# Vision transformer layer: patch embedding, attention, routed expert MLPs, layer norm

A Trainium2 kernel in raw Bass, and a series of changes to it. Each change is traced through the code, then its result is given.

`attention` runs eight groups of 256 tokens through patch embedding, Q/K/V projection, masked softmax, output projection, layer norm and router logits. `experts` then takes 16 experts by four blocks of 512 tokens through a two-layer GELU network whose outputs are normalised, weighted and added into `acc`. Many matmul operands are split into a high and a low part (`XH` and `XL`, or the planes of `w1p`), and `pack_high` and `pack_low` make most of the weight planes. Each engine has its own instruction stream, and counting semaphores such as `s_ph`, `s_w1p`, `s_ln` and `s_y` order producers and consumers. Expert weights and the `p_y` accumulators alternate between two buffers, and each of the two functions opens and closes its own block.

## The inputs

The reference program's inputs, by name, type and shape:

~~~text
x: float32 [128, 3, 64, 64]
L0_tok_W: float32 [768, 192]
L0_attn_w_q: float32 [192, 768]
L0_attn_w_k: float32 [192, 768]
L0_attn_w_v: float32 [192, 768]
L0_attn_w_o: float32 [768, 192]
L0_attn_b_o: float32 [192]
L0_ffn_gate_w: float32 [192, 16]
L0_ffn_gate_b: float32 [16]
L0_ffn_fc1_w: float32 [16, 192, 384]
L0_ffn_fc1_b: float32 [16, 384]
L0_ffn_ln_w: float32 [16, 384]
L0_ffn_ln_b: float32 [16, 384]
L0_ffn_fc2_w: float32 [16, 384, 192]
L0_ffn_fc2_b: float32 [16, 192]
~~~

## The kernel

This version passes the check below. Parts that the changes do not touch are left out, as marked.

~~~python
from contextlib import ExitStack
import concourse.bass as bass
from concourse import mybir
F32 = mybir.dt.float32
F32R = mybir.dt.float32r
ALU = mybir.AluOpType
ACT = mybir.ActivationFunctionType
AX = mybir.AxisListType
P = 128
H = 64
PATCH = 16
IMAGES, CHANNELS, SIDE = 128, 3, 64
SEQ = (SIDE // PATCH) ** 2
TOK = IMAGES * SEQ
NT = TOK // P
KC = CHANNELS * PATCH * PATCH // P
D = 192
DB = D - P
HEADS, DH = 12, 64
INNER = HEADS * DH
IC = INNER // P
SCALE = 1.0 / 8.0
MASKED = -1e30
E = 16
F = 384
FC = F // P
SHARED, ROUTE = 1, 3
NEG_INF = -1e9
EPS = 1e-5
GT = 2
GTOK = GT * P
NG = NT // GT
ST = 4
STOK = ST * P
NQ = NT // ST
STEPS = E * NQ
YW = 256
CW = D + 2
SUMG, SUMSQ = D, D + 2
ITEMS = 2 * FC + 2 * GT
NQK = 2 * IC // 2
EVACS = IC // 2 + 2 * (IC // 2) + 2 * GT
C_ID, C_MASK, C_ONES, C_EYE, C_ROW, C_HALF, C_QUAD, C_FOLD, C_END = 0, 128, 160, 288, 432, 440, 456, 464, 592
def need(eng, sem, count):
    if not (isinstance(count, int) and count <= 0):
        eng.wait_ge(sem, count)
def held(eng, sem, count):
    need(eng, sem, count)
    eng.nop(nofuse=True)
def pairs(eng, n, body):
    for k in (0, 1):
        body(k, k)
    with eng.Fori(1, n // 2 - 1) as turn:
        for k in (0, 1):
            body(turn * 2 + k, k)
    for k in (n - 2, n - 1):
        body(k, k % 2)
def stack_terms(w, xh, xl):
    return [(w[:, 0, :], xh[:, 0, :]), (w[:, 0, :], xl[:, 0, :]), (w[:, 1, :], xh[:, 0, :]),
            (w[:, 2, :], xh[:, 1, :]), (w[:, 3, :], xl[:, 1, :])]
def pack_high(copy, w, raw):
    copy(w[:, 0, :], raw[:, 0, :])
    copy(w[0:H, 2, :], raw[0:H, 1, :])
    return copy(w[H:P, 3, :], raw[H:P, 1, :])
def pack_low(eng, w, raw):
    eng.tensor_tensor(w[:, 1, :], raw[:, 0, :], w[:, 0, :].bitcast(F32), ALU.subtract)
    eng.tensor_tensor(w[H:P, 2, :], raw[H:P, 1, :], w[H:P, 3, :].bitcast(F32), ALU.subtract)
    return eng.tensor_tensor(w[0:H, 3, :], raw[0:H, 1, :], w[0:H, 2, :].bitcast(F32), ALU.subtract)
def hidden_chunk(pe, bank, w1p, XH, XL, f, q):
    cols = slice(q * STOK, (q + 1) * STOK)
    terms = stack_terms(w1p[:, :, f * P:(f + 1) * P], XH[:, :, cols], XL[:, :, cols])
    for k, (w, x) in enumerate(terms):
        mm = pe.matmul(bank[:, :], w, x, start=(k == 0), stop=(k == len(terms) - 1))
    return mm
def attention(nc, ins, consts, gate_pack, XH, XL, acc, logit, crep, lnb, lnw, fb1, wbuf, w1p0, w2raw, p_h, s_g1):
    with ExitStack() as ctx:
        def sb(name, shape, dt=F32):
            return ctx.enter_context(nc.sbuf_tensor(name, shape, dt))
        def ps(name, shape):
            return ctx.enter_context(nc.psum_tensor(name, shape, F32))
        def sem(name):
            return ctx.enter_context(nc.semaphore(name))
        xin = [sb(f"xin{b}", [P, GT, KC, P]) for b in range(2)]
        tokw = sb("tokw", [P, KC, D])
        wraw = [wbuf[:, :].rearrange("p (c n) -> p c n", c=2)] + \
            [acc[:, j * NT // 2:(j + 1) * NT // 2, :].rearrange("p t d -> p (t d)").rearrange("p (c n) -> p c n", c=2)
             for j in range(2)]
        strip = [sb(f"strip{k}", [P, P]) for k in range(2)]
        logitT = sb("logitT", [E, GTOK])
        gateb = sb("gateb", [P, E])
        graw = sb("graw", [P, 2, E])
        wqkv = sb("wqkv", [P, 4, 3 * INNER], F32R)
        wo = sb("wo", [P, IC, D])
# ... lines 94 to 146 left out
        s_o = sem("s_o")
        s_ln = sem("s_ln")
        s_ve = sem("s_ve")
        s_rstd = sem("s_rstd")
# ... lines 151 to 155 left out
        s_lg = sem("s_lg")
        s_lgc = sem("s_lgc")
        s_lgt = sem("s_lgt")
        s_logit = sem("s_logit")
        s_fb2 = sem("s_fb2")
        s_lnb = sem("s_lnb")
        s_w2 = [sem(f"s_w2{k}") for k in range(2)]
        s_weigh = sem("s_weigh")
        s_cr = sem("s_cr")
        s_crep = sem("s_crep")
        s_w1 = sem("s_w1pre")
        s_small = sem("s_small1")
        block = ctx.enter_context(nc.Block())
        @block.sync
        def _(sp):
            def load_tile(g, b, t):
                sp.dma_start(xin[b][:, t, :, :], ins["patches"][bass.ds(g * GT + t, 1), :, :, :]
                             .rearrange("o p c n -> (o p) c n")).then_inc(s_x[b][t], 16)
            def load_x(g, b):
                need(sp, s_e, g - 1)
                for t in range(GT):
                    load_tile(g, b, t)
            def load_w2(g):
                need(sp, s_cr, 2 * g)
                for k in range(2):
                    sp.dma_start(w2raw[k][:, :, :], ins["fc2_w"][bass.ds(2 * g + k, 1), :, :, :]
                                 .rearrange("o p c n -> (o p) c n")).then_inc(s_w2[k], 16)
            load_tile(0, 0, 0)
            sp.dma_start(tokw[:, :, :], ins["tok_w"]).then_inc(s_tokw, 16)
            load_tile(0, 0, 1)
            sp.dma_start(wraw[0], ins["w_qkv"][0]).then_inc(s_wraw[0], 16)
            sp.dma_start(consts[:, :], ins["consts"]).then_inc(s_const, 16)
            sp.dma_start(wraw[1], ins["w_qkv"][1]).then_inc(s_wraw[1], 16)
            sp.dma_start(wraw[2], ins["w_qkv"][2]).then_inc(s_wraw[2], 16)
            sp.dma_start(bo[:, :], ins["b_o"].to_broadcast([P, D])).then_inc(s_bo, 16)
            sp.dma_start(graw[:, :, :], ins["gate_w"]).then_inc(s_graw, 16)
            load_x(1, 1)
            sp.dma_start(lnb[:, :, :], ins["ln_b"]).then_inc(s_lnb, 16)
            load_w2(0)
            sp.dma_start(wo[:, :, :], ins["w_o"]).then_inc(s_wo, 16)
            sp.dma_start(gateb[:, :], ins["gate_b"].to_broadcast([P, E])).then_inc(s_gateb, 16)
            sp.dma_start(crep[:, :], ins["fc2_b"]).then_inc(s_fb2, 16)
            sp.dma_start(lnw[:, :, :], ins["ln_w"]).then_inc(s_small, 16)
            for k in range(2):
# ... lines 200 to 215 left out
        def _(pool):
# ... lines 217 to 221 left out
            def norm_group(g):
                held(pool, s_ln, 3 * GT * (g + 1))
                pool.tensor_scalar(vareps[:, :], meanvar[:, :, 1], EPS, None, ALU.add).then_inc(s_ve, 1)
                need(pool, s_ve, g + 1)
                need(pool, s_x1, g)
# ... lines 227 to 229 left out
            def weigh(g):
                for k in range(2):
                    count = 4 * (2 * g + k)
                    held(pool, s_cr, 2 * g + k - 1)
                    pool.tensor_tensor(strip[k][:, :], consts[:, bass.ds(C_EYE + E - 2 * g - k, P)],
                                       consts[:, C_ONES:C_ONES + P], ALU.mult).then_inc(s_weigh, 1)
                    held(pool, s_w2[k], 16 * (g + 1))
                    w = w2raw[k]
# ... lines 238 to 240 left out
                    for c in (1, 2):
                        need(pool, s_weigh, count + 1 + c)
                        pool.tensor_tensor(w[:, 0, :], w[:, 0, :], w[:, c, :], ALU.add).then_inc(s_weigh, 1)
            pool.wait_ge(s_lnb, 16)
            weigh(0)
# ... lines 246 to 252 left out
        def _(act):
            def copy_row(g):
                need(act, s_e, g + 1)
                need(act, s_t0, g)
                need(act, s_res, g)
                rows = p_row[:, 0:GT * D].rearrange("p (t d) -> p t d", t=GT)
                act.copy(h0row[:, :, 0:D], rows)
                act.copy(h0row[:, :, D:D + DB], rows[:, :, P:D]).then_inc(s_row, 1)
            def high0(g, b):
                need(act, s_t0, g + 1)
                act.copy(h0hi[b][:, :, :], p_row[:, :].rearrange("p (c n) -> p c n", c=2)).then_inc(s_hi0, 1)
            def high1(g):
                need(act, s_t1, g + 1)
                act.copy(XH[:, :, bass.ds(g * GTOK, GTOK)],
                         p_row[:, :].rearrange("p (c n) -> p c n", c=2)).then_inc(s_hi1, 1)
            def copy_qkv(g, b, item):
# ... lines 269 to 279 left out
                else:
                    t, part = (item - IC) // 2, (item - IC) % 2
                    act.copy(v[b][:, t, part * F:part * F + F], bank[:, 0:F]).then_inc(s_qevac, 1)
            def exps(g, t):
                need(act, s_soft, 6 * (GT * g + t) + 3)
                act.activation(probs[:, :, :], probs[:, :, :], ACT.Exp).then_inc(s_exp, 1)
            def copy_ot(g, t):
                need(act, s_av, GT * g + t + 1)
                act.copy(oT[t][:, :, :], p_o[:, 0:INNER].rearrange("p (c n) -> p c n", c=IC)).then_inc(s_ot, 1)
            def copy_logits(g):
                need(act, s_lg, g + 1)
                need(act, s_lgt, g)
                act.copy(logitT[:, :], p_lg[0:E, 0:GTOK]).then_inc(s_lgc, 1)
            copy_row(0)
            high0(0, 0)
# ... lines 295 to 297 left out
            def body(g, b):
                nxt = not (isinstance(g, int) and g == NG - 1)
                if nxt:
                    copy_row(g + 1)
                    high0(g + 1, 1 - b)
                if nxt:
                    exps(g, 0)
                    for item in range(IC // 2 + 1):
                        copy_qkv(g + 1, 1 - b, item)
                exps(g, 1)
                copy_ot(g, 0)
                if nxt:
                    for item in range(IC // 2 + 1, IC + 2):
                        copy_qkv(g + 1, 1 - b, item)
                copy_ot(g, 1)
                if not (isinstance(g, int) and g == 0):
                    high1(g - 1)
                if nxt:
                    copy_qkv(g + 1, 1 - b, IC + 2)
                if isinstance(g, int) and g == NG - 2:
                    exps(g + 1, 0)
                if nxt:
                    copy_qkv(g + 1, 1 - b, IC + 3)
                if not (isinstance(g, int) and g == 0):
                    copy_logits(g - 1)
# ... lines 323 to 326 left out
        def _(dve):
            def residual(g):
                need(dve, s_row, g + 1)
                dve.tensor_tensor(acc[:, bass.ds(g * GT, GT), :], h0row[:, :, 0:D],
                                  bo[:, :].unsqueeze(1).to_broadcast([P, GT, D]), ALU.add).then_inc(s_res, 1)
            def low0(g, b):
                need(dve, s_hi0, g + 1)
                dve.tensor_tensor(h0lo[b][:, :, :], p_row[:, :].rearrange("p (c n) -> p c n", c=2),
                                  h0hi[b][:, :, :].bitcast(F32), ALU.subtract).then_inc(s_lo0, 1)
            def low1(g):
                need(dve, s_hi1, g + 1)
                cols = bass.ds(g * GTOK, GTOK)
                dve.tensor_tensor(XL[:, :, cols], p_row[:, :].rearrange("p (c n) -> p c n", c=2),
                                  XH[:, :, cols].bitcast(F32), ALU.subtract).then_inc(s_lo1, 1)
            def shift(g, t):
                n = GT * g + t
                need(dve, s_sc, n + 1)
                need(dve, s_pt, n)
                dve.scalar_tensor_tensor(out=probs[:, :, :], in0=p_sc[:, :, :], scalar=SCALE,
                                         in1=mask.unsqueeze(1).to_broadcast([P, HEADS, 32]),
                                         op0=ALU.mult, op1=ALU.add).then_inc(s_soft, 1)
                need(dve, s_soft, 6 * n + 1)
                dve.tensor_reduce(smax[:, :], probs[:, :, :], AX.X, ALU.max).then_inc(s_soft, 1)
                need(dve, s_soft, 6 * n + 2)
                dve.tensor_tensor(probs[:, :, :], probs[:, :, :],
                                  smax[:, :].unsqueeze(2).to_broadcast([P, HEADS, 32]), ALU.subtract) \
                   .then_inc(s_soft, 1)
            def normalise(g, t):
                n = GT * g + t
                need(dve, s_exp, n + 1)
                dve.tensor_reduce(ssum[:, :], probs[:, :, :], AX.X, ALU.add).then_inc(s_soft, 1)
                need(dve, s_soft, 6 * n + 4)
                dve.reciprocal(srec[:, :], ssum[:, :]).then_inc(s_soft, 1)
                need(dve, s_soft, 6 * n + 5)
                dve.tensor_tensor(probs[:, :, :], probs[:, :, :],
                                  srec[:, :].unsqueeze(2).to_broadcast([P, HEADS, 32]), ALU.mult) \
                   .then_inc(s_soft, 1)
                need(dve, s_soft, 6 * n + 6)
                need(dve, s_av, n - 1)
                for q in range(4):
                    rows = slice(32 * q, 32 * q + 32)
                    last = dve.transpose(pT[t][rows, :, 32 * q:32 * q + 32], probs[rows, :, :])
                last.then_inc(s_pt, 1)
            def add_residual(g, t):
                n = GT * g + t
                need(dve, s_o, n + 1)
                dve.tensor_tensor(z[t][:, :], p_o[:, 0:D],
                                  acc[:, bass.ds(g * GT + t, 1), :].rearrange("p o d -> p (o d)"), ALU.add) \
                   .then_inc(s_ln, 1)
                need(dve, s_ln, 3 * n + 1)
                dve.bn_stats(stats[:, t, :], z[t][:, :]).then_inc(s_ln, 1)
                held(dve, s_ln, 3 * n + 2)
                dve.bn_aggr(meanvar[:, t, :], stats[:, t, :]).then_inc(s_ln, 1)
            def norm_rows(g):
                need(dve, s_rstd, g + 1)
                need(dve, s_t1, g)
                need(dve, s_acc, g)
                for t in range(GT):
                    for cols, part in ((slice(0, D), z[t][:, :]), (slice(D, D + DB), z[t][:, P:D])):
                        last = dve.tensor_scalar(x1row[:, t, cols], part, meanvar[:, t, 0:1], rstd[:, t:t + 1],
                                                 ALU.subtract, ALU.mult)
                last.then_inc(s_x1, 1)
            def add_gate(g):
                need(dve, s_lgt, g + 1)
                dve.tensor_tensor(logit[:, bass.ds(g * GT, GT), :],
                                  p_lg[:, GTOK:GTOK + GT * E].rearrange("p (t e) -> p t e", t=GT),
                                  gateb[:, :].unsqueeze(1).to_broadcast([P, GT, E]), ALU.add) \
                   .then_inc(s_logit, 1)
            for j in range(3):
                w = wqkv[:, :, j * INNER:(j + 1) * INNER]
                dve.wait_ge(s_wraw[j], 16)
                pack_high(dve.tensor_copy, w, wraw[j]).then_inc(s_packh, 1)
                if j == 1:
                    low0(0, 0)
                dve.wait_ge(s_packh, j + 1)
                pack_low(dve, w, wraw[j]).then_inc(s_packl, 1)
            dve.wait_ge(s_const, 16)
            dve.wait_ge(s_bo, 16)
            residual(0)
            dve.wait_ge(s_graw, 16)
            pack_high(dve.tensor_copy, gate_pack, graw).then_inc(s_packh, 1)
            dve.wait_ge(s_packh, 4)
            pack_low(dve, gate_pack, graw).then_inc(s_packl, 1)
            dve.wait_ge(s_gateb, 16)
            dve.wait_ge(s_zero, 4 + GT)
            def body(g, b):
                nxt = not (isinstance(g, int) and g == NG - 1)
                if nxt:
                    shift(g, 0)
                    low0(g + 1, 1 - b)
                    normalise(g, 0)
                shift(g, 1)
                if nxt:
                    residual(g + 1)
                if not (isinstance(g, int) and g <= 1):
                    add_gate(g - 2)
                normalise(g, 1)
                add_residual(g, 0)
                if isinstance(g, int) and g == NG - 2:
                    dve.wait_ge(s_w1, 16)
                    w1raw0 = wbuf[:, 0:2 * F].rearrange("p (c n) -> p c n", c=2)
                    pack_high(dve.tensor_copy, w1p0, w1raw0).then_inc(s_packh, 1)
                    dve.wait_ge(s_packh, 5)
                    pack_low(dve, w1p0, w1raw0).then_inc(s_packl, 1)
                if not (isinstance(g, int) and g == 0):
                    low1(g - 1)
                if isinstance(g, int) and g == NG - 2:
                    shift(g + 1, 0)
                add_residual(g, 1)
                if isinstance(g, int) and g == NG - 2:
                    normalise(g + 1, 0)
                norm_rows(g)
            pairs(dve, NG, body)
            add_gate(NG - 2)
            dve.wait_ge(s_fb2, 16)
            dve.wait_ge(s_cr, E)
            dve.tensor_tensor(crep[:, :], p_cr[:, 0:D], crep[:, :], ALU.add).then_inc(s_crep, 1)
            low1(NG - 1)
            add_gate(NG - 1)
        @block.tensor
        def _(pe):
            def embed(g, b):
                need(pe, s_hi0, g)
                need(pe, s_lo0, g)
                if not isinstance(g, int) or g >= 3:
                    pe.wait_ge(s_hi1, g - 2)
# ... lines 453 to 459 left out
            def turn_rows(rows):
                for c in range(2):
                    for t in range(GT):
                        mm = pe.transpose(p_row[:, (c * GT + t) * P:(c * GT + t + 1) * P],
                                          rows[:, t, c * P:(c + 1) * P], ident)
                return mm
            def transpose0(g):
                need(pe, s_row, g + 1)
                turn_rows(h0row).then_inc(s_t0, 1)
            def transpose1(g):
                need(pe, s_x1, g + 1)
                after = min(g + 3, NG) if isinstance(g, int) else g + 3
                need(pe, s_hi0, after)
                need(pe, s_lo0, after)
                need(pe, s_hi1, g)
                need(pe, s_lo1, g)
                turn_rows(x1row).then_inc(s_t1, 1)
# ... lines 477 to 518 left out
            def project(g, t):
                need(pe, s_ot, GT * g + t + 1)
                for c in range(IC):
                    mm = pe.matmul(p_o[:, 0:D], oT[t][:, c, :], wo[:, c, :], start=(c == 0), stop=(c == IC - 1))
                mm.then_inc(s_o, 1)
            def router(g):
                need(pe, s_hi1, g + 1)
                need(pe, s_lo1, g + 1)
                need(pe, s_logit, g)
                cols = bass.ds(g * GTOK, GTOK)
                terms = stack_terms(gate_pack, XH[:, :, cols], XL[:, :, cols])
                for k, (w, x) in enumerate(terms):
                    mm = pe.matmul(p_lg[0:E, 0:GTOK], w, x, start=(k == 0), stop=(k == len(terms) - 1))
                mm.then_inc(s_lg, 1)
            def turn_logits(g):
                held(pe, s_lgc, g + 1)
                for t in range(GT):
                    mm = pe.transpose(p_lg[:, GTOK + t * E:GTOK + (t + 1) * E], logitT[:, t * P:(t + 1) * P],
                                      ident[0:E, 0:E])
                mm.then_inc(s_lgt, 1)
            def constant_rows(g, k):
                need(pe, s_weigh, 4 * (2 * g + k + 1))
                first, last = (isinstance(g, int) and g == n and k == m for n, m in ((0, 0), (NG - 1, 1)))
                mm = pe.matmul(p_cr[:, 0:D], strip[k][:, :], w2raw[k][:, 0, :], start=first, stop=last,
                               skip_group_check=True)
                mm.then_inc(s_cr, 1)
            def first_hidden(f):
# ... lines 546 to 550 left out
                pe.wait_ge(s_packl, 5)
                hidden_chunk(pe, p_h[f], w1p0, XH, XL, f, 0).then_inc(s_g1, 1)
            pe.wait_ge(s_tokw, 16)
            embed(0, 0)
            pe.wait_ge(s_const, 16)
            transpose0(0)
            for item in range(ITEMS):
                pe.wait_ge(s_packl, min(3, 1 + item // (IC // 2)))
                qkv(0, 0, item)
            pe.wait_ge(s_zero, 4 + GT)
            pe.wait_ge(s_wo, 16)
            def body(g, b):
                nxt = not (isinstance(g, int) and g == NG - 1)
                if nxt:
                    embed(g + 1, 1 - b)
                if not (isinstance(g, int) and g <= 1):
                    turn_logits(g - 2)
                if nxt:
                    score(g, b, 0)
                    transpose0(g + 1)
                constant_rows(g, 0)
                score(g, b, 1)
                constant_rows(g, 1)
                if not nxt:
                    first_hidden(0)
                    first_hidden(1)
                if nxt:
                    for item in range(IC // 2 + 1):
                        qkv(g + 1, 1 - b, item)
                attend(g, b, 0)
                if not nxt:
                    first_hidden(2)
                if nxt:
                    for item in range(IC // 2 + 1, IC):
                        qkv(g + 1, 1 - b, item)
                project(g, 0)
                if nxt:
                    for item in range(IC, IC + 2):
                        qkv(g + 1, 1 - b, item)
                attend(g, b, 1)
                if not (isinstance(g, int) and g == 0):
                    transpose1(g - 1)
                if nxt:
                    qkv(g + 1, 1 - b, IC + 2)
                if isinstance(g, int) and g == NG - 2:
                    score(g + 1, 1 - b, 0)
                project(g, 1)
                if nxt:
                    qkv(g + 1, 1 - b, IC + 3)
                if not (isinstance(g, int) and g == 0):
                    router(g - 1)
            pairs(pe, NG, body)
            turn_logits(NG - 2)
            transpose1(NG - 1)
            router(NG - 1)
            turn_logits(NG - 1)
def experts(nc, ins, consts, XH, XL, acc, logit, crep, lnw, fb1, wbuf, w1p0, w2raw, p_h, s_g1, out):
    with ExitStack() as ctx:
        def sb(name, shape, dt=F32):
            return ctx.enter_context(nc.sbuf_tensor(name, shape, dt))
        def ps(name, shape):
            return ctx.enter_context(nc.psum_tensor(name, shape, F32))
        def sem(name):
            return ctx.enter_context(nc.semaphore(name))
        w1raw = [wbuf[:, b * 2 * F:(b + 1) * 2 * F].rearrange("p (c n) -> p c n", c=2) for b in range(2)]
        w1p = [w1p0, sb("w1p1", [P, 4, F], F32R)]
        w2s = sb("w2s", [P, FC, D])
        w2t = sb("w2t", [P, D])
# ... lines 619 to 655 left out
        p_w = ps("p_w", [P, 512])
        p_y = [ps(f"p_y{b}", [P, ST, YW]) for b in range(2)]
        ident = consts[:, C_ID:C_ID + P]
        ones = consts[:, C_ONES:C_ONES + P]
        rowmask = consts[:, C_ROW:C_ROW + 8]
        half = consts[:, C_HALF:C_HALF + NT]
        quad = consts[:, C_QUAD:C_QUAD + 8]
        s_w1 = [sem(f"s_w1raw{b}") for b in range(2)]
        s_b1 = [sem(f"s_b1{b}") for b in range(2)]
        s_w2 = [sem(f"s_w2raw{b}") for b in range(2)]
        s_ph = sem("s_ph")
        s_w1p = sem("s_w1p")
        s_wlow = sem("s_wlow")
        s_w2s = sem("s_w2s")
        s_mean = sem("s_mean")
        s_cen = sem("s_cen")
        s_chi = sem("s_chi")
        s_cp = sem("s_cp")
        s_pad = sem("s_pad")
        s_r = sem("s_r")
        s_rexp = sem("s_rexp")
        s_crow = sem("s_crow")
# ... lines 678 to 704 left out
            def load_bias(e, b):
                need(sp, s_gelu, FC * NQ * (e - 1))
                sp.dma_start(fb1[b][:, :], ins["fc1_b"][bass.ds(e, 1), :, :].rearrange("o p c -> (o p) c")) \
                   .then_inc(s_b1[b], 16)
# ... lines 709 to 727 left out
        def _(pool):
            def scale_w2(e, b):
# ... lines 730 to 734 left out
                need(pool, s_w2s, 3 * e + 1)
                pool.tensor_tensor(w2t[:, :], w2s[:, 0, :], w2s[:, 1, :], ALU.add).then_inc(s_w2s, 1)
                need(pool, s_w2s, 3 * e + 2)
                pool.tensor_tensor(w2t[:, :], w2t[:, :], w2s[:, 2, :], ALU.add).then_inc(s_w2s, 1)
            def sum_squares(i, b):
                need(pool, s_sq, i + 1)
                need(pool, s_sqs, i)
                pool.tensor_tensor(sq01[:, :], sq[:, 0, :], sq[:, 1, :], ALU.add).then_inc(s_sq01, 1)
                need(pool, s_sq01, i + 1)
                need(pool, s_sqt, i - 1)
                pool.tensor_tensor(sqsum[b][:, :], sq01[:, :], sq[:, 2, :], ALU.add).then_inc(s_sqs, 1)
            def factors(i, b, expert, q):
                need(pool, s_sums, 3 * i + 3)
                pool.tensor_tensor(sumg2[:, :], sums[b][:, :], sums[b][:, :], ALU.mult).then_inc(s_v, 1)
                need(pool, s_v, 4 * i + 1)
                pool.tensor_tensor(varn[:, :], sqn[b][:, :], sumg2[:, :], ALU.subtract).then_inc(s_v, 1)
                held(pool, s_v, 4 * i + 2)
                pool.tensor_scalar(vare[:, :], varn[:, :], 0.0, EPS * F * F, ALU.max, ALU.add).then_inc(s_v, 1)
                need(pool, s_v, 4 * i + 3)
                pool.tensor_tensor(rn[:, :], vare[:, :], half[:, 0:ST], ALU.pow).then_inc(s_v, 1)
# ... lines 755 to 759 left out
            def final_deviation(q):
                tiles = slice(q * ST, (q + 1) * ST)
                pool.wait_ge(s_fa, (q + 1) * ST)
                pool.tensor_scalar(ve2[:, tiles], mv2[:, tiles, 1], EPS, None, ALU.add).then_inc(s_fp, 1)
                pool.wait_ge(s_fp, 2 * q + 1)
                pool.tensor_tensor(rs2[:, tiles], ve2[:, tiles], half[:, 0:ST], ALU.pow).then_inc(s_fp, 1)
            scale_w2(0, 0)
            for b in range(2):
                pool.memset(c_hi[b][:, :, D:D + 1].bitcast(F32), 1.0)
                pool.memset(c_hi[b][:, :, D + 1:CW].bitcast(F32), 0.0)
                last = pool.memset(c_lo[b][:, :, D:CW].bitcast(F32), 0.0)
            last.then_inc(s_pad, 1)
            pool.tensor_tensor(crows[:, :, :], crep[:, :].unsqueeze(1).to_broadcast([P, 8, D]),
                               rowmask.unsqueeze(2).to_broadcast([P, 8, D]), ALU.mult).then_inc(s_crow, 1)
            pool.wait_ge(s_ph, 1)
            w, raw = w1p[1], w1raw[1]
            for k, (low, whole, high) in enumerate(((w[:, 1, :], raw[:, 0, :], w[:, 0, :]),
                                                    (w[H:P, 2, :], raw[H:P, 1, :], w[H:P, 3, :]),
                                                    (w[0:H, 3, :], raw[0:H, 1, :], w[0:H, 2, :]))):
                need(pool, s_wlow, k)
                pool.tensor_tensor(low, whole, high.bitcast(F32), ALU.subtract).then_inc(s_wlow if k < 2 else s_w1p, 1)
            def body(e, b):
                last = isinstance(e, int) and e == E - 1
                for q in range(NQ):
                    i = e * NQ + q
                    sum_squares(i, q % 2)
                    if isinstance(e, int) and i == 1:
                        pool.wait_ge(s_r, R_COMBN)
                    if not (isinstance(e, int) and i == 0):
                        factors(i - 1, (q + 1) % 2, e if q else e - 1, (q - 1) % NQ)
                    if q == 0 and not last:
                        scale_w2(e + 1, 1 - b)
                    if last and q >= 2:
                        final_deviation(q - 2)
# ... lines 794 to 798 left out
        def _(act):
            def gelus(i, b, e_b):
                for f in range(FC):
# ... lines 802 to 804 left out
                        need(act, s_sq, i - 1)
                    act.activation(g[b][:, f, :], p_h[f][:, :], ACT.Gelu, bias=fb1[e_b][:, f:f + 1]) \
                       .then_inc(s_gelu, 1)
                    need(act, s_gelu, FC * i + f + 1)
                    if f == 0:
                        need(act, s_y, i - 1)
                    act.copy(g_hi[b][:, f, :], g[b][:, f, :]).then_inc(s_hi, 1)
                need(act, s_sqs, i)
                act.activation(sq[:, :, :], g[b][:, :, :], ACT.Square).then_inc(s_sq, 1)
            pack_high(act.copy, w1p[1], w1raw[1]).then_inc(s_ph, 1)
            act.wait_ge(s_r, 3)
            act.activation(prob[:, :, 0:E], logit[:, :, :], ACT.Exp).then_inc(s_rexp, 1)
            def body(e, b):
                need(act, s_b1[b], 16 * ((e - b) // 2))
                for q in range(NQ):
                    gelus(e * NQ + q, q % 2, b)
            pairs(act, E, body)
            for t in range(NT - 2):
                act.wait_ge(s_shift, t // ST + 1)
                act.activation(res[:, t, :], acc[:, t, :], ACT.Identity, bias=shift2[:, t:t + 1],
                               scale=rs2[:, t:t + 1]).then_inc(s_res, 1)
        @block.vector
        def _(dve):
            def pack_w1(e, b):
                need(dve, s_w1[b], 16 * ((e - b) // 2))
                need(dve, s_g1, FC * NQ * (e - 1))
                pack_high(dve.tensor_copy, w1p[b], w1raw[b]).then_inc(s_ph, 1)
                need(dve, s_ph, e)
                pack_low(dve, w1p[b], w1raw[b]).then_inc(s_w1p, 1)
            def pack_w2(e, b):
                need(dve, s_mean, e + 1)
                dve.scalar_tensor_tensor(out=w2c[:, :, :], in0=p_w[:, 0:D].unsqueeze(1).to_broadcast([P, FC, D]),
                                         scalar=-1.0 / F, in1=w2s[:, :, :], op0=ALU.mult, op1=ALU.add) \
                   .then_inc(s_cen, 1)
                need(dve, s_cen, e + 1)
                need(dve, s_y, NQ * (e - 1))
                dve.tensor_copy(c_hi[b][:, :, 0:D], w2c[:, :, :]).then_inc(s_chi, 1)
                need(dve, s_chi, e + 1)
                dve.tensor_tensor(c_lo[b][:, :, 0:D], w2c[:, :, :], c_hi[b][:, :, 0:D].bitcast(F32),
                                  ALU.subtract).then_inc(s_cp, 1)
            def split(i, b, f):
                need(dve, s_hi, FC * i + f + 1)
                if f == 0:
                    need(dve, s_y, i - 1)
                dve.tensor_tensor(g_lo[b][:, f, :], g[b][:, f, :], g_hi[b][:, f, :].bitcast(F32),
                                  ALU.subtract).then_inc(s_lo, 1)
            def fold_squares(i, b):
                need(dve, s_sqs, i + 1)
                need(dve, s_sqq, 3 * i)
                need(dve, s_y, i - 1)
                dve.transpose(sqT[:, :], sqsum[b][:, :]).then_inc(s_sqt, 1)
                need(dve, s_sqt, i + 1)
                dve.tensor_reduce(sqq[:, :], sqT[:, :].rearrange("p (n k) -> p n k", k=32), AX.X, ALU.add) \
                   .then_inc(s_sqq, 1)
                need(dve, s_sqq, 3 * i + 1)
                dve.tensor_copy(sqp[b][:, :, 0], sqq[:, :]).then_inc(s_sqq, 1)
                need(dve, s_sqq, 3 * i + 2)
                dve.tensor_tensor(sqp[b][:, :, 1], sqq[:, :], sqp[b][:, :, 0].bitcast(F32), ALU.subtract) \
                   .then_inc(s_sqq, 1)
            def copy_sums(i, b):
                need(dve, s_y, i + 1)
                need(dve, s_v, 4 * (i - 2) + 2)
                dve.tensor_copy(sums[b][:, :], p_y[b][:, :, SUMG]).then_inc(s_sums, 1)
                need(dve, s_sums, 3 * (i - 1) + 3)
                dve.tensor_tensor(sqm[:, :, :], p_y[b][:, 0, SUMSQ:SUMSQ + STOK // 16]
                                  .rearrange("p (t k) -> p t k", k=8),
                                  quad.unsqueeze(1).to_broadcast([P, ST, 8]), ALU.mult).then_inc(s_sums, 1)
                need(dve, s_sums, 3 * i + 2)
                dve.tensor_reduce(sqn[b][:, :], sqm[:, :, :], AX.X, ALU.add).then_inc(s_sums, 1)
            def add_out(i, b, q):
                need(dve, s_scale, i + 1)
# ... lines 876 to 882 left out
            def r(ins):
                step[0] += 1
                ins.then_inc(s_r, 1)
                dve.wait_ge(s_r, step[0])
            def router_logits():
                dve.tensor_copy(fold[:, :], consts[:, C_FOLD:C_FOLD + P])
                dve.memset(prob[:, :, E:E + 8], -1.0)
                r(dve.memset(logit[:, :, 0:SHARED], NEG_INF))
                r(dve.tensor_reduce(lmax[:, :], logit[:, :, :], AX.X, ALU.max))
                r(dve.tensor_tensor(logit[:, :, :], logit[:, :, :],
                                    lmax[:, :].unsqueeze(2).to_broadcast([P, NT, E]), ALU.subtract))
# ... lines 894 to 913 left out
            def copy_comb():
                dve.wait_ge(s_combt, 1)
                dve.tensor_copy(combT[:, :, :], p_w[:, 0:2 * P].rearrange("p (c n) -> p c n", c=2)) \
                   .then_inc(s_combs, 1)
            def add_constant(j):
                dve.wait_ge(s_init, j + 1)
                dve.tensor_tensor(acc[:, 2 * j:2 * j + 2, :], p_w[:, 0:2 * D].rearrange("p (t d) -> p t d", t=2),
                                  acc[:, 2 * j:2 * j + 2, :], ALU.add).then_inc(s_initd, 1)
            def final_stats(q):
                dve.wait_ge(s_ev, STEPS - NQ + q + 1)
                for t in range(q * ST, (q + 1) * ST):
                    dve.bn_stats(st2[:, t, :], acc[:, t, :]).then_inc(s_f, 1)
                for t in range(q * ST, (q + 1) * ST):
                    dve.wait_ge(s_f, 1 + t)
                    dve.bn_aggr(mv2[:, t, :], st2[:, t, :]).then_inc(s_fa, 1)
            def final_shift(q):
                tiles = slice(q * ST, (q + 1) * ST)
                dve.wait_ge(s_fp, 2 * q + 2)
                dve.scalar_tensor_tensor(out=shift2[:, tiles], in0=mv2[:, tiles, 0], scalar=-1.0, in1=rs2[:, tiles],
                                         op0=ALU.mult, op1=ALU.mult).then_inc(s_shift, 1)
# ... lines 934 to 939 left out
            def body(e, b):
                last = isinstance(e, int) and e == E - 1
                first = isinstance(e, int) and e == 0
                for q in range(NQ):
                    i = e * NQ + q
                    constants = isinstance(e, int) and (e, q) in CONSTANT_AT
                    more = not (last and q == NQ - 1)
                    if not (first and q == 0):
                        copy_sums(i - 1, (q + 1) % 2)
                    if constants:
                        add_constant(2 * CONSTANT_AT.index((e, q)))
                    if more:
                        split(i + 1, (q + 1) % 2, 0)
                    fold_squares(i, q % 2)
                    if more:
                        split(i + 1, (q + 1) % 2, 1)
                        split(i + 1, (q + 1) % 2, 2)
                    if constants:
                        add_constant(2 * CONSTANT_AT.index((e, q)) + 1)
                    if first and q == 0:
                        router_weights()
                    else:
                        if last and q == NQ - 1:
                            final_stats(1)
                            final_shift(0)
                        else:
                            add_out(i - 1, (q + 1) % 2, (q - 1) % NQ)
                    if q == 0 and not first and not last:
                        pack_w1(e + 1, 1 - b)
                    if first and q == 2:
                        copy_comb()
                    if q == (1 if isinstance(e, int) and e <= 1 else 2) and not last:
                        pack_w2(e + 1, 1 - b)
                    if last and q == 1:
                        final_stats(0)
# ... lines 975 to 983 left out
            for t in (NT - 2, NT - 1):
                dve.tensor_scalar(res[:, t, :], acc[:, t, :], mv2[:, t, 0:1], rs2[:, t:t + 1],
                                  ALU.subtract, ALU.mult).then_inc(s_resv, 1)
        @block.tensor
        def _(pe):
            def hidden(i, b, q, chunks=range(FC)):
                for f in chunks:
                    need(pe, s_gelu, FC * (i - 1) + f + 1)
                    hidden_chunk(pe, p_h[f], w1p[b], XH, XL, f, q).then_inc(s_g1, 1)
            def outputs(i, b, par):
                need(pe, s_lo, FC * (i + 1))
# ... lines 995 to 1003 left out
                pe.matmul(p_y[par][:, 0, SUMSQ:SUMSQ + STOK // 16], fold[:, :], sqp[par][:, :, :],
                          start=False, stop=True, skip_group_check=True).then_inc(s_y, 1)
            def column_sums(e):
                need(pe, s_w2s, 3 * (e + 1))
                need(pe, s_cen, e)
                if not (isinstance(e, int) and e <= 1):
                    pe.wait_ge(s_initd, NT // 4 if isinstance(e, int) and e == 2 else NT // 2)
                pe.matmul(p_w[:, 0:D], ones, w2t[:, :], start=True, stop=True).then_inc(s_mean, 1)
            def turn_comb():
                pe.wait_ge(s_r, R_COMBN)
# ... lines 1014 to 1018 left out
            def constant(j):
                pe.wait_ge(s_crow, 1)
                pe.wait_ge(s_combs, 1)
                need(pe, s_initd, j)
                pe.wait_ge(s_cen, 3 if j >= NT // 4 else 2)
                for t in (2 * j, 2 * j + 1):
                    mm = pe.matmul(p_w[:, (t % 2) * D:(t % 2 + 1) * D], combT[:, t // 8, :], crows[:, t % 8, :],
                                   start=True, stop=True)
                mm.then_inc(s_init, 1)
            column_sums(0)
            def body(e, b):
                last = isinstance(e, int) and e == E - 1
                for q in range(NQ):
                    i = e * NQ + q
                    if q < NQ - 1:
                        following = (i + 1, b, q + 1)
                    elif not last:
                        need(pe, s_w1p, e + 1)
                        following = (i + 1, 1 - b, 0)
                    else:
                        following = None
                    if isinstance(e, int) and (e, q) in CONSTANT_AT:
                        hidden(*following, [0])
                        constant(2 * CONSTANT_AT.index((e, q)))
                        hidden(*following, [1, 2])
                        constant(2 * CONSTANT_AT.index((e, q)) + 1)
                    elif following:
                        hidden(*following)
                    if q == 1 and not last:
                        column_sums(e + 1)
                    if q == 0:
                        need(pe, s_cp, e + 1)
                    outputs(i, b, q % 2)
                    if isinstance(e, int) and (e, q) == (0, 2):
                        turn_comb()
            pairs(pe, E, body)
R_COMBN = 12
CONSTANT_AT = [(0, 3), (1, 0), (1, 2), (1, 3)]
def vit_layer(nc, ins, out):
    with ExitStack() as ctx:
        def sb(name, shape, dt=F32):
            return ctx.enter_context(nc.sbuf_tensor(name, shape, dt))
        consts = sb("consts", [P, C_END])
        gate_pack = sb("gate_pack", [P, 4, E], F32R)
        XH = sb("XH", [P, 2, TOK], F32R)
        XL = sb("XL", [P, 2, TOK], F32R)
# ... lines 1065 to 1073 left out
        p_h = [ctx.enter_context(nc.psum_tensor(f"p_h{f}", [P, STOK], F32)) for f in range(FC)]
        s_g1 = ctx.enter_context(nc.semaphore("s_g1"))
        attention(nc, ins, consts, gate_pack, XH, XL, acc, logit, crep, lnb, lnw, fb1, wbuf, w1p0, w2raw, p_h, s_g1)
        experts(nc, ins, consts, XH, XL, acc, logit, crep, lnw, fb1, wbuf, w1p0, w2raw, p_h, s_g1, out)
def kernel(**inputs):
# ... lines 1079 to 1082 left out
    def doubled(w):
        return np.stack([w[:P], np.concatenate([w[P:], w[P:]])], axis=1)
    def by_chunk(w, c):
        return w.reshape(c, P, -1).transpose(1, 0, 2)
# ... lines 1087 to 1117 left out
    ins = {k: nc.dram_tensor(f"in_{k}", w.shape, F32, kind="ExternalInput").ap() for k, w in arrays.items()}
    out = nc.dram_tensor("out_0", (IMAGES, SEQ, D), F32, kind="ExternalOutput").ap()
# ... lines 1120 to 1123 left out
~~~

## The check

Each version is built for the chip and then run in the instruction-level simulator with its race detector on. The run must end, and the outputs must be finite and agree with the reference within bounds. A version can fail by a data race (a PSUM bank conflict among them), a semaphore race, a deadlock, NaN or inf, wrong values, a read of memory that it has not written, or a refusal by the build. The simulator fills memory that was never written with NaN and refuses most reads of bytes that still belong to an earlier tile.

## Change 1, to the kernel above

~~~diff
--- before.py
+++ after.py
@@ -58,14 +58,14 @@
 def stack_terms(w, xh, xl):
     return [(w[:, 0, :], xh[:, 0, :]), (w[:, 0, :], xl[:, 0, :]), (w[:, 1, :], xh[:, 0, :]),
             (w[:, 2, :], xh[:, 1, :]), (w[:, 3, :], xl[:, 1, :])]
-def pack_high(copy, w, raw):
-    copy(w[:, 0, :], raw[:, 0, :])
-    copy(w[0:H, 2, :], raw[0:H, 1, :])
-    return copy(w[H:P, 3, :], raw[H:P, 1, :])
-def pack_low(eng, w, raw):
-    eng.tensor_tensor(w[:, 1, :], raw[:, 0, :], w[:, 0, :].bitcast(F32), ALU.subtract)
-    eng.tensor_tensor(w[H:P, 2, :], raw[H:P, 1, :], w[H:P, 3, :].bitcast(F32), ALU.subtract)
-    return eng.tensor_tensor(w[0:H, 3, :], raw[0:H, 1, :], w[0:H, 2, :].bitcast(F32), ALU.subtract)
+def pack_high(dve, w, raw):
+    dve.tensor_copy(w[:, 0, :], raw[:, 0, :])
+    dve.tensor_copy(w[0:H, 2, :], raw[0:H, 1, :])
+    return dve.tensor_copy(w[H:P, 3, :], raw[H:P, 1, :])
+def pack_low(dve, w, raw):
+    dve.tensor_tensor(w[:, 1, :], raw[:, 0, :], w[:, 0, :].bitcast(F32), ALU.subtract)
+    dve.tensor_tensor(w[H:P, 2, :], raw[H:P, 1, :], w[H:P, 3, :].bitcast(F32), ALU.subtract)
+    return dve.tensor_tensor(w[0:H, 3, :], raw[0:H, 1, :], w[0:H, 2, :].bitcast(F32), ALU.subtract)
 def hidden_chunk(pe, bank, w1p, XH, XL, f, q):
     cols = slice(q * STOK, (q + 1) * STOK)
     terms = stack_terms(w1p[:, :, f * P:(f + 1) * P], XH[:, :, cols], XL[:, :, cols])
@@ -395,7 +395,7 @@
             for j in range(3):
                 w = wqkv[:, :, j * INNER:(j + 1) * INNER]
                 dve.wait_ge(s_wraw[j], 16)
-                pack_high(dve.tensor_copy, w, wraw[j]).then_inc(s_packh, 1)
+                pack_high(dve, w, wraw[j]).then_inc(s_packh, 1)
                 if j == 1:
                     low0(0, 0)
                 dve.wait_ge(s_packh, j + 1)
@@ -404,7 +404,7 @@
             dve.wait_ge(s_bo, 16)
             residual(0)
             dve.wait_ge(s_graw, 16)
-            pack_high(dve.tensor_copy, gate_pack, graw).then_inc(s_packh, 1)
+            pack_high(dve, gate_pack, graw).then_inc(s_packh, 1)
             dve.wait_ge(s_packh, 4)
             pack_low(dve, gate_pack, graw).then_inc(s_packl, 1)
             dve.wait_ge(s_gateb, 16)
@@ -425,7 +425,7 @@
                 if isinstance(g, int) and g == NG - 2:
                     dve.wait_ge(s_w1, 16)
                     w1raw0 = wbuf[:, 0:2 * F].rearrange("p (c n) -> p c n", c=2)
-                    pack_high(dve.tensor_copy, w1p0, w1raw0).then_inc(s_packh, 1)
+                    pack_high(dve, w1p0, w1raw0).then_inc(s_packh, 1)
                     dve.wait_ge(s_packh, 5)
                     pack_low(dve, w1p0, w1raw0).then_inc(s_packl, 1)
                 if not (isinstance(g, int) and g == 0):
@@ -440,7 +440,7 @@
             add_gate(NG - 2)
             dve.wait_ge(s_fb2, 16)
             dve.wait_ge(s_cr, E)
-            dve.tensor_tensor(crep[:, :], p_cr[:, 0:D], crep[:, :], ALU.add).then_inc(s_crep, 1)
+            dve.tensor_tensor(crep[:, :], p_cr[:, 0:D], crep[:, :], ALU.add)
             low1(NG - 1)
             add_gate(NG - 1)
         @block.tensor
@@ -665,7 +665,6 @@
         s_w2 = [sem(f"s_w2raw{b}") for b in range(2)]
         s_ph = sem("s_ph")
         s_w1p = sem("s_w1p")
-        s_wlow = sem("s_wlow")
         s_w2s = sem("s_w2s")
         s_mean = sem("s_mean")
         s_cen = sem("s_cen")
@@ -771,13 +770,6 @@
             last.then_inc(s_pad, 1)
             pool.tensor_tensor(crows[:, :, :], crep[:, :].unsqueeze(1).to_broadcast([P, 8, D]),
                                rowmask.unsqueeze(2).to_broadcast([P, 8, D]), ALU.mult).then_inc(s_crow, 1)
-            pool.wait_ge(s_ph, 1)
-            w, raw = w1p[1], w1raw[1]
-            for k, (low, whole, high) in enumerate(((w[:, 1, :], raw[:, 0, :], w[:, 0, :]),
-                                                    (w[H:P, 2, :], raw[H:P, 1, :], w[H:P, 3, :]),
-                                                    (w[0:H, 3, :], raw[0:H, 1, :], w[0:H, 2, :]))):
-                need(pool, s_wlow, k)
-                pool.tensor_tensor(low, whole, high.bitcast(F32), ALU.subtract).then_inc(s_wlow if k < 2 else s_w1p, 1)
             def body(e, b):
                 last = isinstance(e, int) and e == E - 1
                 for q in range(NQ):
@@ -811,7 +803,6 @@
                     act.copy(g_hi[b][:, f, :], g[b][:, f, :]).then_inc(s_hi, 1)
                 need(act, s_sqs, i)
                 act.activation(sq[:, :, :], g[b][:, :, :], ACT.Square).then_inc(s_sq, 1)
-            pack_high(act.copy, w1p[1], w1raw[1]).then_inc(s_ph, 1)
             act.wait_ge(s_r, 3)
             act.activation(prob[:, :, 0:E], logit[:, :, :], ACT.Exp).then_inc(s_rexp, 1)
             def body(e, b):
@@ -828,7 +819,7 @@
             def pack_w1(e, b):
                 need(dve, s_w1[b], 16 * ((e - b) // 2))
                 need(dve, s_g1, FC * NQ * (e - 1))
-                pack_high(dve.tensor_copy, w1p[b], w1raw[b]).then_inc(s_ph, 1)
+                pack_high(dve, w1p[b], w1raw[b]).then_inc(s_ph, 1)
                 need(dve, s_ph, e)
                 pack_low(dve, w1p[b], w1raw[b]).then_inc(s_w1p, 1)
             def pack_w2(e, b):
@@ -948,6 +939,8 @@
                         copy_sums(i - 1, (q + 1) % 2)
                     if constants:
                         add_constant(2 * CONSTANT_AT.index((e, q)))
+                    if first and q == 0:
+                        pack_w1(1, 1)
                     if more:
                         split(i + 1, (q + 1) % 2, 0)
                     fold_squares(i, q % 2)
~~~

The change moves the packing of `w1p[1]` from the scalar and GPSIMD engines to one vector-engine call, `pack_w1(1, 1)`, and drops the increment of `s_crep`. Two things are to be checked: whether `s_ph` and `s_w1p` still reach each awaited count only once the packing it stands for is done, and whether the write of `crep` is ordered before the GPSIMD read into `crows`.

`pack_w1(1, 1)` evaluates `16 * ((e - b) // 2)` and `FC * NQ * (e - 1)`; both are 0, so neither becomes a wait. `pack_high` raises `s_ph` to 1, `need(dve, s_ph, e)` awaits that 1, and `pack_low` raises `s_w1p` to 1. Experts 2 to 15 are packed at e = 1 to 14 with one increment each, so `need(pe, s_w1p, e + 1)` names expert e + 1. Each increment rides on a third operation. Start partitions run 0, 0, 64 in `pack_high` and 0, 64, 0 in `pack_low`. The Trainium skill, page "PSUM — Partial Sum Buffer", calls the vector engine's queue strict FIFO, so whatever the start quadrants, the increment on the third covers the first two.

`crep` is written in the block of `attention` and read into `crows` in that of `experts`. `s_crep` is local to `attention` and not an argument of `experts`, so it never held that read, and no printed line waits for it. The passing kernel orders it by the end of the first block, closed with its `ExitStack` before `experts` is called. That end remains.

Verdict: it passes the check.

Result: the version passed the check.

## Change 2, to the kernel above

~~~diff
--- before.py
+++ after.py
@@ -37,8 +37,7 @@
 YW = 256
 CW = D + 2
 SUMG, SUMSQ = D, D + 2
-ITEMS = 2 * FC + 2 * GT
-NQK = 2 * IC // 2
+ITEMS = 2 * (IC // 2) + 2 * GT
 EVACS = IC // 2 + 2 * (IC // 2) + 2 * GT
 C_ID, C_MASK, C_ONES, C_EYE, C_ROW, C_HALF, C_QUAD, C_FOLD, C_END = 0, 128, 160, 288, 432, 440, 456, 464, 592
 def need(eng, sem, count):
@@ -66,6 +65,9 @@
     eng.tensor_tensor(w[:, 1, :], raw[:, 0, :], w[:, 0, :].bitcast(F32), ALU.subtract)
     eng.tensor_tensor(w[H:P, 2, :], raw[H:P, 1, :], w[H:P, 3, :].bitcast(F32), ALU.subtract)
     return eng.tensor_tensor(w[0:H, 3, :], raw[0:H, 1, :], w[0:H, 2, :].bitcast(F32), ALU.subtract)
+def keep_busy(pe, bank, operands, n):
+    for _ in range(n):
+        pe.matmul(bank[:, 0:256], operands[:, 0:P], operands, start=True, stop=True)
 def hidden_chunk(pe, bank, w1p, XH, XL, f, q):
     cols = slice(q * STOK, (q + 1) * STOK)
     terms = stack_terms(w1p[:, :, f * P:(f + 1) * P], XH[:, :, cols], XL[:, :, cols])
@@ -601,7 +603,10 @@
                     router(g - 1)
             pairs(pe, NG, body)
             turn_logits(NG - 2)
+            pe.wait_ge(s_ln, 3 * (NT - 1) + 1)
+            keep_busy(pe, p_o, consts[:, 0:256], 3)
             transpose1(NG - 1)
+            keep_busy(pe, p_o, consts[:, 0:256], 2)
             router(NG - 1)
             turn_logits(NG - 1)
 def experts(nc, ins, consts, XH, XL, acc, logit, crep, lnw, fb1, wbuf, w1p0, w2raw, p_h, s_g1, out):
@@ -1025,6 +1030,7 @@
                     mm = pe.matmul(p_w[:, (t % 2) * D:(t % 2 + 1) * D], combT[:, t // 8, :], crows[:, t % 8, :],
                                    start=True, stop=True)
                 mm.then_inc(s_init, 1)
+            keep_busy(pe, p_y[1][:, 0, :], consts[:, 0:256], 5)
             column_sums(0)
             def body(e, b):
                 last = isinstance(e, int) and e == E - 1
~~~

The change adds `keep_busy` matmuls into `p_o` and `p_y[1]`, rewrites `ITEMS` and deletes `NQK`. Two things are to be checked: whether the wait on `s_ln` at `3 * (NT - 1) + 1` places the writes of `p_o` after its last reader, and whether `outputs` replaces what the added matmuls leave in `p_y[1]`, data and written-bits alike, before `copy_sums` reads it.

`add_residual(7, 1)`, n = 15, reads `p_o` after `need(dve, s_o, n + 1)` at 16. Each n adds three to `s_ln`: the addition, `bn_stats`, `bn_aggr`. Fifteen earlier n give 45, and `bn_stats` of n = 15 awaits 46 itself, so only the addition that reads `p_o` supplies the 46th. The scalar read in `copy_ot(7, 1)` is over before `project(7, 1)`, which awaits `s_ot` at 16. The wait at 46 puts the added writes behind both readers.

The five matmuls leave data and set bits in columns 0:256 of tile 0 of `p_y[1]`. The Trainium skill, page "PSUM — Partial Sum Buffer", says that a starting matmul clears the bits of its whole bank on the 32-partition quadrants it writes, and any other adds where a bit is set. `outputs` uses `p_y[1]` at i = 1, 3, 5 and on, ending with `start=False` on columns 194:226. Step 3 meets step 1's set bits there, and the kernel's 64 steps are correct, so each call replaces what it finds. Matmuls complete in program order, and `copy_sums(1, 1)` awaits `s_y` at 2. `ITEMS` stays 6 + 4 = 10, and no printed line uses `NQK`.

Verdict: it passes the check.

Result: the version passed the check.

## Change 3, on top of change 2

~~~diff
--- before.py
+++ after.py
@@ -37,7 +37,8 @@
 YW = 256
 CW = D + 2
 SUMG, SUMSQ = D, D + 2
-ITEMS = 2 * (IC // 2) + 2 * GT
+ITEMS = 2 * FC + 2 * GT
+NQK = 2 * IC // 2
 EVACS = IC // 2 + 2 * (IC // 2) + 2 * GT
 C_ID, C_MASK, C_ONES, C_EYE, C_ROW, C_HALF, C_QUAD, C_FOLD, C_END = 0, 128, 160, 288, 432, 440, 456, 464, 592
 def need(eng, sem, count):
@@ -953,6 +954,8 @@
                         copy_sums(i - 1, (q + 1) % 2)
                     if constants:
                         add_constant(2 * CONSTANT_AT.index((e, q)))
+                    if first and q == 0:
+                        pack_w1(1, 1)
                     if more:
                         split(i + 1, (q + 1) % 2, 0)
                     fold_squares(i, q % 2)
@@ -1030,7 +1033,6 @@
                     mm = pe.matmul(p_w[:, (t % 2) * D:(t % 2 + 1) * D], combT[:, t // 8, :], crows[:, t % 8, :],
                                    start=True, stop=True)
                 mm.then_inc(s_init, 1)
-            keep_busy(pe, p_y[1][:, 0, :], consts[:, 0:256], 5)
             column_sums(0)
             def body(e, b):
                 last = isinstance(e, int) and e == E - 1
~~~

The change adds a vector-engine call `pack_w1(1, 1)` in the first expert step, restores `NQK` and removes the `keep_busy` matmuls into `p_y[1]`. Two things are to be checked: whether all writes of `w1p[1]` by the scalar, GPSIMD and vector engines are ordered against one another, and whether each awaited count of `s_ph` and `s_w1p` still stands for the packing its waiter needs.

In the version it starts from, `pack_high(act.copy, w1p[1], w1raw[1])` writes the high planes and raises `s_ph` to 1. GPSIMD passes `pool.wait_ge(s_ph, 1)`, and its first subtraction reads `w[:, 0, :]` and increments `s_wlow`, which `need(pool, s_wlow, k)` consumes on GPSIMD itself. The added `pack_w1(1, 1)` has waits of 16 * 0 and 12 * 0, so both vanish. It stands at the head of the first step, ahead of `need(dve, s_sqs, i + 1)` in `fold_squares`. Its first `tensor_copy` rewrites `w1p[1][:, 0, :]` while the GPSIMD subtraction may still be reading that plane. Nothing in the call orders the write after the read, so this is a data race.

The counts are broken too. Expert 1 now adds 2 to `s_ph` and 2 to `s_w1p`. `need(pe, s_w1p, e + 1)` at e = 1 asks for 2, a count that expert 1 alone now reaches. That wait comes at the last q of e = 1, so the overwrite in the first step is met first.

Verdict: it fails with a data race.

Result: the version failed with a data race.

~~~text
RaceCondition: Single-core race (core 0)
WRITE(w1p1) without proper synchronization with prior op READ(w1p1) which is Pool instruction #110, but this WRITE is only synchronized with Pool instructions through #108.
Prior Instruction I-3040 :  PL TensorTensor wait:S[s_ph]>=1 out=[dt.float32r@w1p1_set+384:[[1536, 128], [1, 384]]] in=[dt.float32@wbuf_set+768:[[1536, 128], [1, 384]], dt.float32@w1p1_set:[[1536, 128], [1, 384]]] op=AluOpType.subtract  update:S[s_wlow]++1
Current Instruction I-4422 : DVE TensorCopy out=[dt.float32r@w1p1_set:[[1536, 128], [1, 384]]] in=[dt.float32@wbuf_set+768:[[1536, 128], [1, 384]]] 
~~~
